# A change to a kernel

A Trainium2 kernel in raw Bass. Each change is traced through the code before it is run; then its result is given, and at the end why.

## The inputs

From the reference program:

~~~python
kernel_name = 'mk_perceiver_d2_seqx_r4_52f1ef'
~~~

The reference program's inputs, by name, type and shape:

~~~text
x: float32 [8, 64, 256]
ctx_1024: float32 [8, 1024, 256]
mask_BxSxS2_bk0: bool [8, 64, 1024]
L0_xattn_Wq: float32 [256, 256]
L0_xattn_Wkv: float32 [512, 256]
L0_xattn_Wo: float32 [256, 256]
L0_xattn_nbias: float32 [1]
L0_attn_W_B: float32 [256, 256]
L0_attn_b_B: float32 [256]
L0_attn_W_C: float32 [256, 256]
L0_attn_b_C: float32 [256]
L0_attn_W_dt1: float32 [256, 64]
L0_attn_b_dt1: float32 [64]
L0_attn_W_dt2: float32 [64, 256]
L0_attn_b_dt2: float32 [256]
L0_attn_omega_base: float32 [256]
L0_attn_D: float32 [256]
L0_attn_W_out: float32 [256, 256]
L0_attn_b_out: float32 [256]
L0_ffn_q_w: float32 [256, 256]
L0_ffn_q_b: float32 [256]
L0_ffn_k_w: float32 [256, 128]
L0_ffn_k_b: float32 [128]
L0_ffn_v_w: float32 [256, 128]
L0_ffn_v_b: float32 [128]
L0_ffn_o_w: float32 [256, 256]
L0_ffn_o_b: float32 [256]
L0_ffn_router_w: float32 [256, 8]
L0_ffn_router_b: float32 [8]
L0_ffn_w1: float32 [8, 256, 512]
L0_ffn_b1: float32 [8, 512]
L0_ffn_w2: float32 [8, 512, 256]
L0_ffn_b2: float32 [8, 256]
L1_xattn_w_q: float32 [256, 1024]
L1_xattn_w_k: float32 [256, 1024]
L1_xattn_w_v: float32 [256, 1024]
L1_xattn_w_o: float32 [1024, 256]
L1_attn_Wq: float32 [256, 512]
L1_attn_bq: float32 [512]
L1_attn_Wk: float32 [256, 512]
L1_attn_bk: float32 [512]
L1_attn_Wv: float32 [256, 512]
L1_attn_bv: float32 [512]
L1_attn_Wo: float32 [512, 256]
L1_attn_bo: float32 [256]
L1_attn_alpha: float32 [8, 64]
L1_attn_aug_param: float32 [1, 8, 64]
L1_attn_ln_scale: float32 [256]
L1_attn_ln_bias: float32 [256]
L1_ffn_Wg: float32 [256, 8]
L1_ffn_bg: float32 [8]
L1_ffn_W1: float32 [8, 256, 1024]
L1_ffn_b1: float32 [8, 1024]
L1_ffn_W2: float32 [8, 1024, 256]
L1_ffn_b2: float32 [8, 256]
~~~

## The kernel

This version passes the check below. Parts that the changes do not touch are left out, as marked.

~~~python
import concourse.bass as bass
from concourse import mybir
from contextlib import ExitStack
F32 = mybir.dt.float32
F32R = mybir.dt.float32r
BF16 = mybir.dt.bfloat16
U8 = mybir.dt.uint8
ALU = mybir.AluOpType
ACT = mybir.ActivationFunctionType
AX = mybir.AxisListType.X
P = 128
B, T, D = 8, 64, 256
NT = B * T
TT = NT // P
DC = D // P
# ... lines 16 to 20 left out
def bc(ap, axis, n):
    v = ap.unsqueeze(axis)
    shape = list(v.shape)
    shape[axis] = n
    return v.broadcast_to(shape)
# ... lines 26 to 35 left out
    def step(ins, wait=True):
# ... lines 37 to 41 left out
class Core:
    def __init__(self, nc, ctx):
        self.nc, self.ctx, self.sems = nc, ctx, []
        self.x = self.sb("resid", [P, TT, D])
        self.xn = self.sb("xn", [P, TT, D])
        self.xnT = self.sb("xnT", [P, DC, NT])
        self.ident = self.sb("ident", [P, P])
        self.stats = self.sb("stats", [P, TT, 6])
        self.meanvar = self.sb("meanvar", [P, TT, 2])
        self.vareps = self.sb("vareps", [P, TT])
        self.std = self.sb("std", [P, TT])
        self.rstd = self.sb("rstd", [P, TT])
        self.newton = self.sb("newton", [P, TT])
        self.psum = ctx.enter_context(nc.psum_tensor("ps", [P, 4096], F32))
        self.ps = [self.psum[:, 1024 * i:1024 * i + 1024] for i in range(4)]
    def sb(self, name, shape, dt=F32, ctx=None):
        return (ctx or self.ctx).enter_context(self.nc.sbuf_tensor(name, shape, dt))
    def sem(self, name):
        s = self.nc.alloc_semaphore(name=name)
        self.sems.append(s)
        return s
    def retire_sems(self):
        old, self.sems = self.sems, []
        return old
    def warm(self, bank, count):
        for _ in range(count):
# ... lines 68 to 70 left out
class Norm:
    def __init__(self, core, tag):
        self.c = core
        self.var = core.sem(tag + "_ln_var")
        self.std = core.sem(tag + "_ln_std")
        self.xn = core.sem(tag + "_xn_ready")
        self.xnT_psum = core.sem(tag + "_xnT_psum")
        self.xnT = core.sem(tag + "_xnT_ready")
    def vector_stats(self, step, src, first=0):
# ... lines 80 to 84 left out
    def vector_norm(self, eng, step, src, dst, eps, ready, first=0):
# ... lines 86 to 99 left out
    def vector(self, eng, step, first=0):
# ... lines 101 to 138 left out
def xattn0(core, x_d, ctxT_d, maskT_d, wqT_d, wkvT_d, woT_d, nbias_d):
    nc = core.nc
    H, HD = 16, 16
    HC = P // HD
    RT, HR = 4, 2
    NU, NP = 4, 4
# ... lines 145 to 147 left out
    with ExitStack() as ctx:
        sb = lambda name, shape, dt=F32: core.sb("a_" + name, shape, dt, ctx)
        sem = lambda name: core.sem("a_" + name)
        wq = sb("wq", [P, DC, D])
# ... lines 152 to 185 left out
        o_ready, y_psum, x_out = sem("o_ready"), sem("y_psum"), sem("x_out")
        split_count = lambda b, c: 2 * DC + DC * (b - 1) + c + 1
        norm = Norm(core, "a")
# ... lines 189 to 192 left out
        block = ctx.enter_context(nc.Block())
# ... lines 194 to 222 left out
        def _(pool):
            g = nc.gpsimd
            step = stepper(pool, pool_step)
            step(g.memset(ident[:], 0.0))
            g.affine_select(out=ident[:], in_=ident[:], compare_op=ALU.not_equal, fill=1.0, base=0,
                            pattern=[[-1, P]], channel_multiplier=1).then_inc(ident_ready, 1)
            step(g.memset(headmask[:], 1.0))
            step(g.affine_select(out=headmask[:], in_=headmask[:], compare_op=ALU.is_ge, fill=0.0,
                                 base=0, pattern=[[-HD, HC]], channel_multiplier=1))
            step(g.affine_select(out=headmask[:], in_=headmask[:], compare_op=ALU.is_ge, fill=0.0,
                                 base=HD - 1, pattern=[[HD, HC]], channel_multiplier=-1))
            step(g.tensor_tensor(halfmask[:], headmask[:, 0:HC // 2], headmask[:, HC // 2:HC], ALU.add))
            g.tensor_tensor(pairmask[:], halfmask[:, 0:2], halfmask[:, 2:4], ALU.add).then_inc(const, 1)
            step(g.memset(spread[:], 0.0))
            g.affine_select(out=spread[:], in_=spread[:], compare_op=ALU.not_equal, fill=1.0, base=-HD,
                            pattern=[[-32, 4], [0, 32]], channel_multiplier=1).then_inc(const, 1)
            g.memset(wo[:], 0.0).then_inc(wo_zero, 1)
            for i in range(2):
                g.memset(v[i][:, :, :, HD:2 * HD], 1.0).then_inc(v_ones, 1)
# ... lines 242 to 335 left out
        def _(dve):
# ... lines 337 to 378 left out
            def residual(j):
                dve.wait_ge(y_psum, j + 1)
                V.tensor_tensor(x[:, 2 * j:2 * j + 2, :], x[:, 2 * j:2 * j + 2, :],
                                core.bank(4 + j).rearrange("p (j d) -> p j d", d=D), ALU.add).then_inc(x_out, 1)
# ... lines 383 to 410 left out
            dve.wait_ge(x_out, 1)
# ... lines 412 to 416 left out
        def _(pe):
# ... lines 418 to 443 left out
            def scores(n):
# ... lines 445 to 450 left out
                for c in range(DC):
                    first = 256 * (n % 2) + P * c
                    for r in range(RT):
                        rows = slice(32 * r, 32 * r + 32)
# ... lines 455 to 499 left out
            pe.wait_ge(norm.xnT, DC)
# ... lines 501 to 542 left out
def memory0(core, a):
# ... lines 544 to 548 left out
    with ExitStack() as ctx:
        sb = lambda name, shape, dt=F32: core.sb("b_" + name, shape, dt, ctx)
        sem = lambda name: core.sem("b_" + name)
        wB, wC, wout = sb("wB", [P, DC, D]), sb("wC", [P, DC, D]), sb("wout", [P, DC, D])
        wdt1, wdt2, bdt1 = sb("wdt1", [P, DC, RANK]), sb("wdt2", [RANK + 1, D]), sb("bdt1", [RANK, 1])
        rows = sb("rows", [P, 3, D])
# ... lines 555 to 577 left out
        y_psum, base_ready, x_out = sem("y_psum"), sem("base_ready"), sem("x_out")
        norm = Norm(core, "b")
        x, xn, xnT = core.x, core.xn, core.xnT
        part = lambda v, h: v[:, 2 * h:2 * h + 2, :]
        sums = lambda i, h: core.bank(i + h).rearrange("p (j d) -> p j d", d=D)
        block = ctx.enter_context(nc.Block())
        @block.sync
        def _(sp):
            for dst, src in ((skip, "D"), (omega, "omega_base")):
                sp.dma_start(dst[:], a["L0_attn_" + src].partition_broadcast(P)).then_inc(e_in, 16)
            sp.dma_start(wdt1[:], a["L0_attn_W_dt1"].rearrange("(c p) o -> p c o", p=P)).then_inc(dt_in, 16)
            sp.dma_start(wdt2[0:RANK, :], a["L0_attn_W_dt2"]).then_inc(dt_in, 16)
            sp.dma_start(wdt2[RANK:RANK + 1, :], a["L0_attn_b_dt2"].partition_broadcast(1)).then_inc(dt_in, 16)
            sp.dma_start(bdt1[:], a["L0_attn_b_dt1"]).then_inc(dt_in, 16)
            for i, src in enumerate(("B", "C", "out")):
                sp.dma_start(rows[:, i, :], a["L0_attn_b_" + src].partition_broadcast(P)).then_inc(rows_in, 16)
            for w, src, done in ((wB, "B", b_in), (wC, "C", c_in), (wout, "out", o_in)):
                sp.dma_start(w[:], a["L0_attn_W_" + src].rearrange("(c p) o -> p c o", p=P)).then_inc(done, 16)
        @block.gpsimd
        def _(pool):
# ... lines 598 to 613 left out
            pool.wait_ge(norm.xn, TT)
# ... lines 615 to 645 left out
        def _(dve):
# ... lines 647 to 649 left out
            def softplus(h):
# ... lines 651 to 657 left out
                V.tensor_tensor(part(poly, h), part(poly, h), bc(omega[:], 1, 2), ALU.mult).then_inc(w_ready, 1)
# ... lines 659 to 696 left out
            V.tensor_tensor(part(x, 0), part(base, 0), sums(2, 0), ALU.add).then_inc(x_out, 1)
            dve.wait_ge(y_psum, TT)
            V.tensor_tensor(part(x, 1), part(base, 1), sums(2, 1), ALU.add).then_inc(x_out, 1)
# ... lines 700 to 773 left out
class Gate:
    def __init__(self, core, ctx, tag, top, scale):
        self.c, self.top, self.scale, self.tag = core, top, scale, tag
        sb = lambda name, shape: core.sb(tag + name, shape, F32, ctx)
        self.rw, self.rb = sb("_gate_w", [P, DC, E]), sb("_gate_b", [P, E])
        self.tri = sb("_gate_tri", [P, E, E])
        self.mx, self.sm = sb("_gate_max", [P, TT]), sb("_gate_sum", [P, TT])
        self.p, self.w = sb("_gate_p", [P, TT, E]), sb("_gate_wt", [P, TT, E])
        self.gt, self.eq = sb("_gate_gt", [P, TT, E, E]), sb("_gate_eq", [P, TT, E, E])
        self.rank = sb("_gate_rank", [P, TT, E])
        self.wT = sb("_gate_wT", [E, NT])
        sem = lambda name: core.sem(tag + "_gate_" + name)
        self.inn, self.const = sem("in"), sem("const")
        self.logits, self.shifted, self.exp = sem("logits"), sem("shifted"), sem("exp")
        self.weights, self.wT_psum, self.wT_ready = sem("weights"), sem("wT_psum"), sem("wT_ready")
    def sync(self, sp, w, b):
        sp.dma_start(self.rw[:], w.rearrange("(c p) e -> p c e", p=P)).then_inc(self.inn, 16)
        sp.dma_start(self.rb[:], b.partition_broadcast(P)).then_inc(self.inn, 16)
    def gpsimd(self, step):
        g = self.c.nc.gpsimd
        step(g.memset(self.tri[:], 1.0))
        g.affine_select(out=self.tri[:], in_=self.tri[:], compare_op=ALU.is_gt, fill=0.0, base=0,
                        pattern=[[1, E], [-1, E]], channel_multiplier=0).then_inc(self.const, 1)
    def vector(self, dve, step):
        V = self.c.nc.vector
# ... lines 799 to 805 left out
        V.tensor_tensor(p[:], p[:], bc(self.mx[:], 2, E), ALU.subtract).then_inc(self.shifted, 1)
# ... lines 807 to 826 left out
        last.then_inc(self.weights, 1)
        dve.wait_ge(self.weights, 1)
    def scalar(self, act):
        A = self.c.nc.scalar
# ... lines 831 to 840 left out
class Experts:
    LAG, RH, RG = 2, 4, 4
    def __init__(self, core, ctx, tag, gate, hidden, func, in_ready, in_count):
        self.c, self.tag, self.gate, self.func = core, tag, gate, func
        self.F, self.NF = hidden, hidden // P
        self.in_ready, self.in_count = in_ready, in_count
        sb = lambda name, shape, dt=F32: core.sb(tag + name, shape, dt, ctx)
        NF, HF = self.NF, self.NF // 2
        self.HF = HF
        self.w1 = [sb(f"_w1_{i}", [P, DC, HF * P]) for i in range(2)]
# ... lines 851 to 853 left out
        self.b1, self.b2 = sb("_b1", [P, E, NF]), sb("_b2", [E, D])
# ... lines 855 to 857 left out
        sem = lambda name: core.sem(tag + "_" + name)
        self.b_in = sem("b_in")
        self.inn = [sem(f"part{i}_in") for i in range(4)]
# ... lines 861 to 870 left out
    def load(self, sp, e, i, w1_d, w2_d):
        rows = self.HF * P
# ... lines 873 to 880 left out
    def sync_first(self, sp, w1_d, b1_d, w2_d, b2_d):
        for i in (0, 2):
            self.load(sp, 0, i, w1_d, w2_d)
        sp.dma_start(self.b1[:], b1_d.rearrange("p (e f) -> p e f", e=E)).then_inc(self.b_in, 16)
        sp.dma_start(self.b2[:], b2_d).then_inc(self.b_in, 16)
        for i in (1, 3):
            self.load(sp, 0, i, w1_d, w2_d)
    def sync(self, sp, w1_d, w2_d):
        with sp.Fori(1, E) as e:
            for i in (0, 2, 1, 3):
                sp.wait_ge(self.hi[i], e)
                sp.wait_ge(self.lo[i], e)
                self.load(sp, e, i, w1_d, w2_d)
# ... lines 894 to 900 left out
    def gpsimd(self, pool):
        def body(e):
            self.low(pool, e, 0)
            self.low(pool, e, 2)
            self.low(pool, e, 1)
            self.low(pool, e, 3)
        with pool.Fori(1, E) as e:
            body(e)
    def wait_slot(self, engine, sem, e, f, ring):
        wait_if_positive(engine, sem, self.NF * e + f + 1 - ring)
    def high(self, act, e, i):
        raw, (hi, _) = self.parts()[i]
        NF, HF = self.NF, self.HF
# ... lines 914 to 916 left out
        self.c.nc.scalar.copy(hi[:], raw[:]).then_inc(self.hi[i], 1)
# ... lines 918 to 920 left out
    def scalar(self, act, inT):
        A, NF = self.c.nc.scalar, self.NF
        def body(e):
            for f in range(NF):
# ... lines 925 to 932 left out
                A.copy(self.hp[0][:, f % self.RG, :], self.h[:, f % self.RH, :]).then_inc(self.h_hi, 1)
# ... lines 934 to 938 left out
        A.copy(self.inp[0][:], inT[:]).then_inc(self.in_hi, 1)
# ... lines 940 to 943 left out
        A.copy(self.gate.wT[:], self.c.bank(0)[0:E, :]).then_inc(self.gate.wT_ready, 1)
    def vector(self, dve, step, inT):
        V, x = self.c.nc.vector, self.c.x
# ... lines 947 to 982 left out
    def tensor(self, pe):
        t, NF, HF = self.c.nc.tensor, self.NF, self.HF
        def first(e, f):
# ... lines 986 to 1019 left out
        pe.wait_ge(self.gate.weights, 1)
# ... lines 1021 to 1032 left out
class Mixture:
    def __init__(self, core, ctx, tag, top, hidden, func, scale, in_ready, weights):
        self.c, self.tag = core, tag
        self.rw, self.rb, self.w1, self.b1, self.w2, self.b2 = weights
        self.gate = Gate(core, ctx, tag, top, scale)
        self.experts = Experts(core, ctx, tag, self.gate, hidden, func, in_ready, DC)
        self.pool_step, self.dve_step = core.sem(tag + "_pool_step"), core.sem(tag + "_dve_step")
# ... lines 1040 to 1047 left out
    def run(self, inT, norm, finished):
        with self.c.nc.Block() as block:
            @block.sync
            def _(sp):
                self.experts.sync(sp, self.w1, self.w2)
            @block.gpsimd
            def _(pool):
                self.c.nc.clear_and_free_semaphores(finished)
                self.experts.gpsimd(pool)
            @block.scalar
            def _(act):
                if norm:
                    norm.scalar(act)
                self.experts.scalar(act, inT)
            @block.vector
            def _(dve):
                step = stepper(dve, self.dve_step)
                if norm:
                    norm.vector(dve, step)
                self.experts.vector(dve, step, inT)
            @block.tensor
            def _(pe):
                if norm:
                    norm.tensor(pe)
                self.gate.tensor_logits(pe, inT)
                self.experts.tensor(pe)
                self.c.warm(0, 5)
def ffn0(core, a):
    nc = core.nc
    finished = core.retire_sems()
    H, HD = 16, 8
    HP = H // 2
    ROWS = 32
    HR = ROWS // HD
    NR = P // ROWS
    with ExitStack() as ctx:
        sem = lambda name: core.sem("c_" + name)
        mlaT = core.sb("c_mlaT", [P, DC, NT], F32, ctx)
        mlaT_ready = sem("mlaT_ready")
        mixture = Mixture(core, ctx, "d", 2, 4 * P, ACT.Gelu, 0.3, mlaT_ready,
                          [a["L0_ffn_" + n] for n in ("router_w", "router_b", "w1", "b1", "w2", "b2")])
        norm = Norm(core, "c")
        x, xn, xnT = core.x, core.xn, core.xnT
        with ExitStack() as inner:
            sb = lambda name, shape, dt=F32: core.sb("c_" + name, shape, dt, inner)
            wq, wk, wv = (sb(n, [P, DC, P]) for n in ("wq", "wk", "wv"))
# ... lines 1094 to 1117 left out
            def _(sp):
                for dst, src, done in ((wk, a["L0_ffn_k_w"], k_in), (wq, a["L0_ffn_q_w"], q_in),
                                       (wv, a["L0_ffn_v_w"], v_in)):
                    sp.dma_start(dst[:], src.rearrange("(c p) o -> p c o", p=P)).then_inc(done, 16)
                for dst, src, done in ((bk, "k_b", k_in), (bq, "q_b", q_in), (bv, "v_b", o_in), (bo, "o_b", o_in)):
                    sp.dma_start(dst[:], a["L0_ffn_" + src]).then_inc(done, 16)
                sp.dma_start(wo[:], a["L0_ffn_o_w"][0:P, :]).then_inc(o_in, 16)
                mixture.prepare_sync(sp)
            @block.gpsimd
            def _(pool):
# ... lines 1128 to 1142 left out
                pool.wait_ge(norm.xn, TT)
                g.tensor_tensor(x[:], x[:], xn[:], ALU.add).then_inc(x_hs, 1)
                mixture.prepare_gpsimd(pool)
            @block.scalar
            def _(act):
# ... lines 1148 to 1161 left out
                def turned(j):
                    for half in range(2):
# ... lines 1164 to 1166 left out
                        A.copy(pT[:, j % 2, 512 * half:512 * half + 512], core.bank(4 + half)).then_inc(pT_ready, 1)
# ... lines 1168 to 1178 left out
                def values(b):
                    act.wait_ge(v_psum, b + 1)
                    for g in range(2):
                        half = slice(T * g, T * g + T)
                        A.copy(vd[half, 4 * b:4 * b + 4, :, g, 0:HD], vp(b)[half, :, :, g, :]).then_inc(vd_ready, 1)
# ... lines 1184 to 1228 left out
            def _(pe):
# ... lines 1230 to 1241 left out
                def scores(j):
# ... lines 1243 to 1245 left out
                    for second, tiles in enumerate((((0, 0), (0, 2), (1, 1), (1, 3)), ((0, 1), (0, 3), (1, 0), (1, 2)))):
                        if second == 1:
                            pe.wait_ge(s_first, NR * (j + 1))
                        for g, r in tiles:
                            b, rows = 2 * j + g, slice(ROWS * r, ROWS * r + ROWS)
# ... lines 1251 to 1294 left out
                project(2, wk).then_inc(k_psum, 1)
                pe.wait_ge(q_in, 32)
                project(3, wq).then_inc(q_psum, 1)
# ... lines 1298 to 1317 left out
                output(0)
# ... lines 1319 to 1325 stand in the diff
    NG = HP // 2
    x, xn, xnT = core.x, core.xn, core.xnT
    with ExitStack() as ctx:
        qc = core.sb("e_qc", [P, DC, B, H * T], F32, ctx)
# ... lines 1330 to 1336 left out
        qb = [core.sb("e_qb_" + n, [P, DC, H * T], F32R, ctx) for n in ("hi", "lo")]
# ... lines 1338 to 1342 left out
        norm = Norm(core, "e")
# ... lines 1344 to 1353 left out
        def act_queries(b, half):
            cols = slice(HALF * P * half, HALF * P * (half + 1))
            nc.scalar.copy(qb[0][:, :, cols], queries_of(b, half)).then_inc(qb_hi, 1)
# ... lines 1357 to 1393 left out
            last.then_inc(s_psum, 1)
# ... lines 1395 to 1401 stand in the diff
            q_psum, q_hi, q_lo = sem("q_psum"), sem("q_hi"), sem("q_lo")
# ... lines 1403 to 1405 left out
            EARLY = 22
            @block.sync
            def _(sp):
                sp.dma_start(wq[:], a["L1_xattn_w_q"].rearrange("(c p) o -> p c o", p=P)).then_inc(wq_in, 16)
                sp.dma_start(wk[:], a["L1_xattn_w_k"].rearrange("(p r) d -> r p d", r=P)).then_inc(wk_in, 16)
                load_features(sp, 0)
                load_keys(sp, 0)
            @block.gpsimd
            def _(pool):
                nc.clear_and_free_semaphores(finished)
                for i in range(2):
                    pool.wait_ge(wk_hi, i + 1)
                    ps = slice(HALF * i, HALF * (i + 1))
                    nc.gpsimd.tensor_tensor(wk2[1][:, ps, :], wk[:, ps, :], wk2[0][:, ps, :].bitcast(F32),
                                            ALU.subtract).then_inc(wk_lo, 1)
                pool_features(pool, 0)
# ... lines 1422 to 1425 left out
            def _(act):
                def high(p):
                    act.wait_ge(q_psum, p + 1)
                    nc.scalar.copy(q2[0][:, p, :], core.bank(2 + p % 2)).then_inc(q_hi, 1)
# ... lines 1430 to 1434 left out
                for p in range(HP):
                    high(p)
                    if p < 2:
                        act.wait_ge(wk_in, 16)
                        ps = slice(HALF * p, HALF * (p + 1))
                        nc.scalar.copy(wk2[0][:, ps, :], wk[:, ps, :]).then_inc(wk_hi, 1)
                    elif p < 4:
                        act.wait_ge(t_in, 16)
                        nc.scalar.copy(cT[0][:, p - 2, :], rawT[:, p - 2, :]).then_inc(t_hi, 1)
# ... lines 1444 to 1452 left out
            def _(dve):
                norm.vector(dve, stepper(dve, dve_step), TT)
                for p in range(HP):
                    dve.wait_ge(q_hi, p + 1)
                    nc.vector.tensor_tensor(q2[1][:, p, :], core.bank(2 + p % 2), q2[0][:, p, :].bitcast(F32),
                                            ALU.subtract).then_inc(q_lo, 1)
                for half in range(2):
                    for u in range(H * half + 1, H * (half + 1), 2):
                        dve.wait_ge(c_psum, u + 1)
                        nc.vector.tensor_scalar(into(u), core.bank(4 + u % NB).rearrange("p (b q) -> p b q", b=B),
                                                HD ** -0.5, None, ALU.mult).then_inc(c_dve, 1)
                        if u == EARLY + 1:
                            dve_maximum(dve, 0, 0)
                        if u == EARLY + 7:
                            dve_divide(dve, 0, 0)
                    dve.wait_ge(c_dve, HP * (half + 1))
                    dve_queries(dve, 0, half)
            @block.tensor
            def _(pe):
                def unit(u):
# ... lines 1473 to 1476 left out
                    rows = slice(HD * (h % 2), HD * (h % 2) + HD)
                    product3(nc, core.bank(4 + u % NB), [w[rows, h // 2, c * P:(c + 1) * P] for w in wk2],
                             [q[rows, h // 2, :] for q in q2], True, True).then_inc(c_psum, 1)
# ... lines 1480 to 1496 left out
        with ExitStack() as inner:
# ... lines 1498 to 1508 left out
            y_psum, x_out, x_stats = sem("y_psum"), sem("x_out"), sem("x_stats")
            block = inner.enter_context(nc.Block())
            @block.sync
            def _(sp):
                for b in range(1, B):
                    sp.wait_ge(t_hi, 2 * b)
                    sp.wait_ge(t_lo, 4 * b)
                    load_features(sp, b)
                    sp.wait_ge(n_hi, 2 * b)
                    sp.wait_ge(n_lo, 4 * b)
# ... lines 1519 to 1526 stand in the diff
                        pool.wait_ge(n_hi, 2 * b + i // 2 + 1)
                        nc.gpsimd.tensor_tensor(cN[1][:, ks, :], raw[:, ks, :], cN[0][:, ks, :].bitcast(F32),
                                                ALU.subtract).then_inc(n_lo, 1)
                keys(0)
                with pool.Fori(1, B) as b:
                    pool_features(pool, b)
                    keys(b)
                pool.wait_ge(wo_hi, 1)
                nc.gpsimd.tensor_tensor(wo2[1], wo[:], wo2[0].bitcast(F32), ALU.subtract).then_inc(wo_lo, 1)
            @block.scalar
            def _(act):
                def context_features(b):
                    act.wait_ge(t_in, 16 * b + 16)
                    wait_if_positive(act, s_psum, HP * b)
                    for c in range(DC):
                        nc.scalar.copy(cT[0][:, c, :], rawT[:, c, :]).then_inc(t_hi, 1)
                def context_keys(b):
                    act.wait_ge(n_in, 16 * b + 16)
                    wait_if_positive(act, o_psum, HP * b)
                    for i in range(2):
                        ks = slice(KT // 2 * i, KT // 2 * (i + 1))
                        nc.scalar.copy(cN[0][:, ks, :], raw[:, ks, :]).then_inc(n_hi, 1)
# ... lines 1549 to 1564 left out
                def attended(p):
                    act.wait_ge(v_psum, p + 1)
                    nc.scalar.copy(o2[0][:, p % 4, :], core.bank(p % 4)).then_inc(oT_act, 1)
                def batch(b):
# ... lines 1569 to 1595 left out
                    else:
                        act.wait_ge(v_in, 32)
                        nc.scalar.copy(wo2[0], wo[:]).then_inc(wo_hi, 1)
# ... lines 1599 to 1607 left out
            def _(dve):
# ... lines 1609 to 1644 left out
                for j in range(TT + 1):
                    if j < TT:
                        dve.wait_ge(y_psum, j + 1)
                        nc.vector.tensor_tensor(x[:, j, :], x[:, j, :], core.bank(4 + j)[:, 0:D], ALU.add
                                                ).then_inc(x_out, 1)
                    if j >= 1:
                        dve.wait_ge(x_out, j)
# ... lines 1652 to 1732 left out
def attn1(core, a, mixture):
    nc = core.nc
    H, HD = 8, 64
# ... lines 1736 to 1738 left out
    x, xn, xnT = core.x, core.xn, core.xnT
    with ExitStack() as ctx:
        sb = lambda name, shape, dt=F32: core.sb("h_" + name, shape, dt, ctx)
        sem = lambda name: core.sem("h_" + name)
        wq, wk, wv = (sb(n, [P, DC, H * HD]) for n in ("wq", "wk", "wv"))
# ... lines 1744 to 1766 left out
        y_psum, x_out, rest_ready, x_stats = sem("y_psum"), sem("x_out"), sem("rest_ready"), sem("x_stats")
        last_ready = sem("last_ready")
        norm, norm2 = Norm(core, "h"), Norm(core, "i")
        Y = lambda j: core.bank(Y_BANKS[j])[:, 0:D]
        block = ctx.enter_context(nc.Block())
        @block.sync
        def _(sp):
            def load(dst, src, sem):
                sp.dma_start(dst[:], a["L1_attn_" + src].rearrange("(c p) o -> p c o", p=P)).then_inc(sem, 16)
            load(wq, "Wq", q_in)
            for dst, src in ((bq, "bq"), (bk, "bk"), (bv, "bv"), (alpha, "alpha"), (aug, "aug_param")):
                sp.dma_start(dst[:], a["L1_attn_" + src]).then_inc(w_in, 16)
            load(wk, "Wk", k_in)
            load(wv, "Wv", v_in)
            load(wo, "Wo", o_in)
            for dst, src in ((bo, "bo"), (lns, "ln_scale"), (lnb, "ln_bias")):
                sp.dma_start(dst[:], a["L1_attn_" + src].partition_broadcast(P)).then_inc(end_in, 16)
            mixture.prepare_sync(sp)
        WEIGHTS = 16 * 5
        @block.gpsimd
        def _(pool):
# ... lines 1788 to 1795 left out
            g.affine_select(out=sel[:], in_=sel[:], compare_op=ALU.is_ge, fill=0.0, base=HD - 1,
                            pattern=[[-2 * HD, HC], [HD, H]], channel_multiplier=-1).then_inc(const, 1)
# ... lines 1798 to 1808 left out
            pool.wait_ge(norm.xn, TT)
            g.tensor_tensor(x[:], x[:], bc(lnb[:], 1, TT), ALU.add).then_inc(x_biased, 1)
# ... lines 1811 to 1816 left out
        def _(act):
# ... lines 1818 to 1829 left out
            for c in range(HC):
                act.wait_ge(v_psum, c + 1)
                A.activation(v[:, c, :], core.bank(6 + c % 2), ACT.Identity, bias=bv[:, c:c + 1]).then_inc(v_ready, 1)
                if c == 0:
                    act.wait_ge(atT_psum, 1)
                    A.copy(atT[:], core.bank(1)[0:H, :]).then_inc(atT_ready, 1)
            norm2.scalar_std(act)
        @block.vector
        def _(dve):
# ... lines 1839 to 1852 left out
            V.tensor_tensor(at[:], lg, bc(mx[:], 2, H), ALU.subtract).then_inc(shifted, 1)
# ... lines 1854 to 1856 left out
            V.tensor_tensor(at[:], at[:], bc(sm[:], 2, H), ALU.mult).then_inc(at_ready, 1)
# ... lines 1858 to 1880 left out
            for j in range(TT + 1):
                if j < TT:
                    V.scalar_tensor_tensor(x[:, j, :], y[:, j, :], core.rstd[:, j:j + 1], x[:, j, :], ALU.mult, ALU.add
                                           ).then_inc(x_out, 1)
                if j >= 1:
                    dve.wait_ge(x_out, j)
# ... lines 1887 to 1889 left out
        def _(pe):
# ... lines 1891 to 1936 left out
            for c in range(HC):
# ... lines 1938 to 1941 left out
                for j in range(TT):
                    last = t.matmul(Y(j), prod[:, c, j * P:(j + 1) * P], wo[:, c, :], start=False, stop=c == HC - 1,
                                    skip_group_check=True)
# ... lines 1945 to 1956 stand in the diff
        self.EXTRA = (NT - 1) // self.BS
        self.NB = E + self.EXTRA
# ... lines 1959 to 1965 stand in the diff
        self.slots = sb("_slots", [P, 2 * P * self.NG])
        self.rows = sb("_rows", [P, self.NP])
        self.order, self.first = sb("_order", [P, E]), sb("_first", [P, E])
        self.steps, self.index = sb("_steps", [P, self.EXTRA]), sb("_index", [P, self.EXTRA])
        self.tri, self.one = sb("_tri", [P, P], BF16), sb("_one", [P, P], BF16)
        self.eye, self.ones = sb("_eye", [P, P], BF16), sb("_ones", [P, P])
# ... lines 1972 to 1978 stand in the diff
        one = slice(e, e + 1) if isinstance(e, int) else bass.ds(e, 1)
        i = k % self.RING
        sp.dma_start(self.w1[i][:], self.w1_d[one, :, :].rearrange("o (c p) f -> (o p) c f", p=P)
                     ).then_inc(self.w1_in[i], 16)
    def load_w2(self, sp, k, e):
        one = slice(e, e + 1) if isinstance(e, int) else bass.ds(e, 1)
        i = k % self.RING
        sp.dma_start(self.w2[i][:], self.w2_d[one, :, :].rearrange("o (f p) d -> (o p) f d", p=P)
                     ).then_inc(self.w2_in[i], 16)
    def load_b1(self, sp, k, e):
        one = slice(e, e + 1) if isinstance(e, int) else bass.ds(e, 1)
        p, first = k // 2, self.BS * (k % 2)
        i = p % (self.RING // 2)
        if k == self.NB - 1:
            for half in range(2):
                cols = slice(self.F // 2 * half, self.F // 2 * (half + 1))
                sp.dma_start(self.b1[i][self.BS * half:self.BS * (half + 1), 0:self.F // 2],
# ... lines 1996 to 1998 left out
        sp.dma_start(self.b1[i][first:first + self.BS, :],
# ... lines 2000 to 2003 left out
    def prepare_sync(self, sp):
# ... lines 2005 to 2011 stand in the diff
    CONSTANTS = 10
    def prepare_gpsimd(self, pool):
# ... lines 2014 to 2017 left out
        step(g.iota(self.rows[:], [[P, self.NP]], base=0, channel_multiplier=1, **exact))
        g.iota(self.order[:], [[1, E]], base=-E, channel_multiplier=0, **exact).then_inc(self.const, 1)
        g.iota(self.first[:], [[-self.BS, E]], base=(E - 1) * self.BS, channel_multiplier=0, **exact).then_inc(self.const, 1)
# ... lines 2021 to 2034 left out
    def run(self):
        core, nc, norm, tag = self.c, self.c.nc, self.norm, self.tag
        x, xn, xnT = core.x, core.xn, core.xnT
        NP, NG, NF, RING, EXTRA, BS = self.NP, self.NG, self.NF, self.RING, self.EXTRA, self.BS
# ... lines 2039 to 2042 left out
        with ExitStack() as ctx:
            sb = lambda name, shape, dt=F32: core.sb(tag + name, shape, dt, ctx)
            sem = lambda name: core.sem(tag + "_" + name)
# ... lines 2046 to 2052 left out
            mx, sm, top = sb("_mx", [P, TT]), sb("_sm", [P, TT]), sb("_top", [P, TT])
# ... lines 2054 to 2059 left out
            slot = sb("_slot", [P, TT])
# ... lines 2061 to 2064 left out
            diag, slotrow = sb("_diag", [P, TT, P]), sb("_slotrow", [P, NT])
            xg = [sb(f"_xg{i}", [P, DC, 2 * P]) for i in range(2)]
# ... lines 2067 to 2072 stand in the diff
            counts, mineT_psum, mineT_ready = sem("counts"), sem("mineT_psum"), sem("mineT_ready")
            expert_ready, diag_ready = sem("expert_ready"), sem("diag_ready")
            row_psum, row_ready = sem("row_psum"), sem("row_ready")
            perm_ready, permT_ready = sem("perm_ready"), sem("permT_ready")
# ... lines 2077 to 2083 stand in the diff
            acc = lambda j: core.bank(5 + j // 2)[:, D * (j % 2):D * (j % 2) + D]
            block = ctx.enter_context(nc.Block())
            @block.sync
            def _(sp):
                def reload(p, experts):
                    sp.wait_ge(h_psum, 2 * (p - RP + 1))
                    for k, e in zip(self.blocks(p), experts):
                        self.load_w1(sp, k, e)
# ... lines 2092 to 2097 left out
                sp.dma_start(self.b2[:], self.b2_d).then_inc(self.b_in, 16)
                for k in range(self.EARLY - 2, RING):
                    if k >= self.EARLY:
                        self.load_w1(sp, k, k)
                    self.load_b1(sp, k, k)
                    if k >= self.EARLY:
# ... lines 2104 to 2106 left out
                for p in range(E // 2, NP):
                    reload(p, chosen[2 * p - E:2 * p - E + 2])
                rows = self.out_d.rearrange("(j p) d -> p j d", p=P)
                for i in range(2):
# ... lines 2111 to 2116 stand in the diff
                norm.scalar(act)
                act.wait_ge(norm.xn, TT)
                A.copy(xs[0][:], xn[:]).then_inc(xs_hi, 1)
# ... lines 2120 to 2122 left out
                A.copy(mineT[:], y_bank[0:E, :]).then_inc(mineT_ready, 1)
                act.wait_ge(row_psum, 1)
                A.copy(slotrow[:], route_bank).then_inc(row_ready, 1)
                def turned(n):
                    act.wait_ge(hT_psum, n + 1)
                    if n >= 2:
                        act.wait_ge(y_psum, n - 1)
# ... lines 2130 to 2137 stand in the diff
                        act.wait_ge(h_biased, n + 1)
                        A.activation(h[n % 2][:], h[n % 2][:], ACT.Silu).then_inc(h_ready, 1)
# ... lines 2140 to 2143 left out
                high(NP - 1)
            @block.vector
            def _(dve):
# ... lines 2147 to 2150 left out
                V.tensor_tensor(xs[1][:], xn[:], xs[0][:].bitcast(F32), ALU.subtract).then_inc(xs_lo, 1)
# ... lines 2152 to 2157 left out
                V.tensor_tensor(lg[:], lg[:], bc(mx[:], 2, E), ALU.subtract).then_inc(shifted, 1)
                dve.wait_ge(shifted, 1)
                step(V.scalar_tensor_tensor(cand[:], lg[:], 0.0, bc(self.order[:], 1, TT), ALU.is_ge, ALU.mult))
                step(V.tensor_reduce(best[:], cand[:], AX, ALU.min))
                V.tensor_tensor(mine[:], bc(self.order[:], 1, TT), bc(best[:], 2, E),
# ... lines 2163 to 2165 left out
                step(V.tensor_tensor(more[:], bc(total, 2, EXTRA), bc(self.steps[:], 1, E), ALU.is_gt))
# ... lines 2167 to 2169 left out
                step(V.scalar_tensor_tensor(jump[:], first_x[:], float(BS), self.first[:], ALU.mult, ALU.add))
                step(V.scalar_tensor_tensor(over[:], rank, float(BS), bc(jump[:], 1, TT), ALU.is_ge, ALU.mult))
                step(V.tensor_tensor(over[:], over[:], rank, ALU.add))
                dve.wait_ge(mine_ready, 1)
                step(V.tensor_tensor(over[:], over[:], mine[:], ALU.mult))
# ... lines 2175 to 2180 stand in the diff
                    for j in range(TT):
                        V.tensor_scalar(perm[g % 2][:, j, :], self.slots[:, 2 * P * g:2 * P * g + 2 * P],
                                        slot[:, j:j + 1], None, ALU.is_equal).then_inc(perm_ready, 1)
                def gathered(g):
                    dve.wait_ge(g_psum, g + 1)
                    if g >= 2:
# ... lines 2187 to 2194 stand in the diff
                for j in range(TT):
                    V.tensor_scalar(diag[:, j, :], core.ident[:], slot[:, j:j + 1], None,
                                    ALU.mult).then_inc(diag_ready, 1)
                step(V.tensor_tensor(before[:], bc(last_x[:], 1, EXTRA), bc(self.index[:], 2, E), ALU.is_le))
# ... lines 2199 to 2202 left out
                step(V.reduce_max(top[:], ex[:], AX))
                step(V.reciprocal(sm[:], sm[:]))
                step(V.tensor_tensor(top[:], top[:], sm[:], ALU.mult))
# ... lines 2206 to 2212 stand in the diff
                    if i == 0:
                        dve.wait_ge(self.b1_in[p % RP], 32 * (p // RP) + 32)
                    if n >= 2:
                        dve.wait_ge(hT_psum, n - 1)
                    V.tensor_tensor(h[n % 2][:], h_bank(n), self.b1[p % RP][:, 4 * P * i:4 * P * i + 4 * P], ALU.add
                                    ).then_inc(h_biased, 1)
                def low(p):
                    dve.wait_ge(y_hi, p + 1)
                    V.tensor_tensor(y[p % 2][1][:], y_bank[:, 0:D], y[p % 2][0][:].bitcast(F32), ALU.subtract
                                    ).then_inc(y_lo, 1)
# ... lines 2223 to 2238 stand in the diff
            @block.tensor
            def _(pe):
# ... lines 2241 to 2243 left out
                for j in range(TT):
                    for c in range(DC):
                        last = t.matmul(route_bank[:, j * E:(j + 1) * E], xnT[:, c, j * P:(j + 1) * P],
# ... lines 2247 to 2273 left out
                def hidden(n):
                    p, i = n // 2, n % 2
                    if i == 0:
                        pe.wait_ge(xg_ready, p // 2 + 1)
                        for k in self.blocks(p):
                            pe.wait_ge(self.w1_in[k % RING], 16 * (k // RING) + 16)
                    if n >= 2:
                        pe.wait_ge(h_biased, n - 1)
                    for c in range(DC):
                        for side in range(2):
                            k, part = (2 * p, side) if alone(p) else (2 * p + side, i)
                            first, at = P * (p % 2) + BS * (k % 2), BS * side
# ... lines 2286 to 2298 left out
                def output(n):
                    p, i = n // 2, n % 2
                    pe.wait_ge(hT_ready, n + 1)
# ... lines 2302 to 2309 stand in the diff
                            at = BS * side
                            last = t.matmul(y_bank[at:at + BS, 0:D], hT[n % 2][:, f, at:at + BS],
                                            self.w2[k % RING][:, 4 * part + f, :], start=i == 0 and f == 0,
# ... lines 2313 to 2324 stand in the diff
                gather(0)
# ... lines 2326 to 2329 left out
                def bias():
                    pe.wait_ge(mineT_ready, 1)
                    pe.wait_ge(self.b_in, 16)
                    for j in range(TT):
                        t.matmul(acc(j), mineT[:, j * P:(j + 1) * P], self.b2[:], start=False, stop=False,
                                 skip_group_check=True)
                for p in range(NP):
# ... lines 2337 to 2340 left out
                    else:
                        for n in steps(p - 1):
# ... lines 2343 to 2349 stand in the diff
                for n in steps(NP - 1):
# ... lines 2351 to 2360 stand in the diff
    with ExitStack() as ctx:
        core = Core(nc, ctx)
        xattn0(core, a["x"], a["ctxT"], a["maskT"], a["L0_xattn_Wq"], a["L0_xattn_Wkv"], a["L0_xattn_Wo"],
# ... lines 2364 to 2371 stand in the diff
    ctx, mask = a.pop("ctx_1024"), a.pop("mask_BxSxS2_bk0")
# ... lines 2373 to 2397 left out
~~~

## The check

Each version is built for the chip and then run in the instruction-level simulator with its race detector on. The run must end, and the outputs must be finite and agree with the reference within bounds. A version can fail by a data race, a semaphore race, a deadlock, NaN or inf, wrong values, a read of memory that it has not written, or a refusal by the build. The simulator fills memory that was never written with NaN and refuses most reads of bytes that still belong to an earlier tile. The race detector takes semaphore waits and drains, with what follows from them, as order. Queue order serves between TensorE's matmuls and transposes, except in the row-tile case below; on another engine it does not order a compute instruction's write after an earlier compute instruction's read, whatever the distance. It also counts as data races, when nothing orders them, two engines on one PSUM bank and 32-partition quadrant, reads included; two matmuls from different row tiles of one tiling mode into one bank and quadrant; and two Pool instructions in which different Q7 cores both read or both write the same 16 partitions, the cores being counted from each operand's start partition. A wait on an engine's compute instruction covers its earlier compute instructions. Most reads of SBUF or PSUM bytes last written under another tensor's name are refused, padding included.

## Change 1, to the kernel above

~~~diff
--- before.py
+++ after.py
@@ -1319,7 +1319,7 @@
                 turn(TT - 1)
                 output(1)
         mixture.run(mlaT, None, finished)
-def xattn1(core, a, finished):
+def xattn1(core, a, finished, early):
     nc = core.nc
     H, HD = 16, 64
     HP = H // 2
@@ -1395,7 +1395,7 @@
         with ExitStack() as inner:
             sb = lambda name, shape, dt=F32: core.sb("e_" + name, shape, dt, inner)
             sem = lambda name: core.sem("e_" + name)
-            wq, wk = sb("wq", [P, DC, H * HD]), sb("wk", [P, HP, D])
+            wq, wk = early.w1, sb("wk", [P, HP, D])
             wk2 = [sb("wk_" + n, [P, HP, D], F32R) for n in ("hi", "lo")]
             q2 = [sb("q_" + n, [P, HP, NT], F32R) for n in ("hi", "lo")]
             wq_in, wk_in, wk_hi, wk_lo = sem("wq_in"), sem("wk_in"), sem("wk_hi"), sem("wk_lo")
@@ -1519,8 +1519,10 @@
                     load_keys(sp, b)
                 sp.dma_start(wv[:], a["L1_xattn_w_v"].rearrange("(c p) o -> p c o", p=P)).then_inc(v_in, 16)
                 sp.dma_start(wo[:], a["L1_xattn_w_o"].rearrange("(h p) o -> p h o", p=P)).then_inc(v_in, 16)
+                early.sync(sp)
             @block.gpsimd
             def _(pool):
+                early.gpsimd()
                 def keys(b):
                     for i in range(4):
                         ks = slice(KT // 4 * i, KT // 4 * (i + 1))
@@ -1945,12 +1947,31 @@
                     if c == HC - 1:
                         last.then_inc(y_psum, 1)
             core.warm(2, 19)
+class Ahead:
+    SLOTS = 8 * P
+    DIRECT = 2
+    def __init__(self, core, tag, w1_d):
+        self.c, self.w1_d = core, w1_d
+        self.w1 = core.sb(tag + "_w1_0", [P, DC, 8 * P])
+        self.zero = core.sb(tag + "_zero", [P, D])
+        self.y_rows = core.nc.dram_tensor(tag + "_y_rows", (self.SLOTS, D), F32).ap()
+        sem = lambda name: core.sem(tag + "_" + name)
+        self.w1_in, self.zeroed, self.zero_out = sem("w1_0_in"), sem("zeroed"), sem("zero_out")
+    def gpsimd(self):
+        self.c.nc.gpsimd.memset(self.zero[:], 0.0).then_inc(self.zeroed, 1)
+    def sync(self, sp):
+        sp.dma_start(self.w1[:], self.w1_d[0, :, :].rearrange("(c p) f -> p c f", p=P)).then_inc(self.w1_in, 16)
+        sp.wait_ge(self.zeroed, 1)
+        first = self.SLOTS - self.DIRECT * P
+        sp.dma_start(self.y_rows[first:, :].rearrange("(i p) d -> p i d", p=P),
+                     bc(self.zero[:], 1, self.DIRECT)).then_inc(self.zero_out, 16)
+    ZEROS = 16
 class Routed:
     RING = 8
     EARLY = 6
     BS = 64
-    def __init__(self, core, ctx, tag, weights, norm, out_d):
-        self.c, self.tag, self.norm, self.out_d = core, tag, norm, out_d
+    def __init__(self, core, ctx, tag, weights, norm, out_d, early):
+        self.c, self.tag, self.norm, self.out_d, self.early = core, tag, norm, out_d, early
         self.rw_d, self.rb_d, self.w1_d, self.b1_d, self.w2_d, self.b2_d = weights
         self.F = 8 * P
         self.NF = self.F // P
@@ -1959,7 +1980,7 @@
         self.NP = (self.NB + 1) // 2
         self.NG = (self.NP + 1) // 2
         sb = lambda name, shape, dt=F32: core.sb(tag + name, shape, dt, ctx)
-        self.w1 = [sb(f"_w1_{i}", [P, DC, self.F]) for i in range(self.EARLY)]
+        self.w1 = [early.w1] + [sb(f"_w1_{i}", [P, DC, self.F]) for i in range(1, self.EARLY)]
         self.w2 = [sb(f"_w2_{i}", [P, self.NF, D]) for i in range(self.EARLY)]
         self.b1 = [sb(f"_b1_{i}", [P, self.F]) for i in range(self.EARLY // 2 - 1)]
         self.rw, self.rb = sb("_gate_w", [P, DC, E]), sb("_gate_b", [P, E])
@@ -1972,7 +1993,7 @@
         sem = lambda name: core.sem(tag + "_" + name)
         self.gate_in, self.b_in, self.const = sem("gate_in"), sem("b_in"), sem("const")
         self.pool_step = sem("pool_step")
-        self.w1_in = [sem(f"w1_{i}_in") for i in range(self.RING)]
+        self.w1_in = [early.w1_in] + [sem(f"w1_{i}_in") for i in range(1, self.RING)]
         self.w2_in = [sem(f"w2_{i}_in") for i in range(self.RING)]
         self.b1_in = [sem(f"b1_{i}_in") for i in range(self.RING // 2)]
     def load_w1(self, sp, k, e):
@@ -2005,7 +2026,8 @@
         sp.dma_start(self.rw[:], self.rw_d.rearrange("(c p) e -> p c e", p=P)).then_inc(self.gate_in, 16)
         sp.dma_start(self.rb[:], self.rb_d.partition_broadcast(P)).then_inc(self.gate_in, 16)
         for k in range(self.EARLY):
-            self.load_w1(sp, k, k)
+            if k > 0:
+                self.load_w1(sp, k, k)
             if k < self.EARLY - 2:
                 self.load_b1(sp, k, k)
             self.load_w2(sp, k, k)
@@ -2067,6 +2089,10 @@
             h = [sb(f"_h{i}", [P, 4 * P]) for i in range(2)]
             hT = [sb(f"_hT{i}", [P, 4, P]) for i in range(2)]
             y = [[sb(f"_y{i}_{n}", [P, D], F32R) for n in ("hi", "lo")] for i in range(2)]
+            whole = [xnT[:, i, 0:D] for i in range(2)]
+            back, place32 = xn, sb("_place32", [P, TT], mybir.dt.uint32)
+            early, VIA = self.early, NP - self.early.DIRECT
+            place_ready, y_out, y_back = sem("place_ready"), sem("y_out"), sem("y_back")
             dve_step = sem("dve_step")
             xs_hi, xs_lo = sem("xs_hi"), sem("xs_lo")
             logits, shifted, exped, mine_ready = sem("logits"), sem("shifted"), sem("exped"), sem("mine_ready")
@@ -2077,7 +2103,7 @@
             g_psum, xg_ready, h_psum, h_biased = sem("g_psum"), sem("xg_ready"), sem("h_psum"), sem("h_biased")
             h_ready, hT_psum, hT_ready, y_psum = sem("h_ready"), sem("hT_psum"), sem("hT_ready"), sem("y_psum")
             y_hi, y_lo, placed = sem("y_hi"), sem("y_lo"), sem("placed")
-            x_out, stored = sem("x_out"), sem("stored")
+            x_out, stored, x_via = sem("x_out"), sem("stored"), sem("x_via")
             gather_bank, y_bank, route_bank = core.bank(0), core.bank(1), core.bank(7)
             h_bank = lambda n: core.bank(2 + n % 2)
             hT_bank = lambda n: core.bank(4 if n % 2 == 0 else 7)
@@ -2111,6 +2137,19 @@
                     sp.wait_ge(x_out, 2 * i + 2)
                     sp.dma_start(rows[:, 2 * i:2 * i + 2, :], x[:, 2 * i:2 * i + 2, :]).then_inc(stored, 16)
                 sp.wait_ge(stored, 32)
+            @block.gpsimd
+            def _(pool):
+                g = nc.gpsimd
+                rows = lambda j: bass.IndirectOffsetOnAxis(ap=place32[:, j:j + 1], axis=0)
+                pool.wait_ge(place_ready, 1)
+                pool.wait_ge(early.zero_out, early.ZEROS)
+                for p in range(VIA):
+                    pool.wait_ge(y_hi, p + 1)
+                    g.dma_start(early.y_rows[P * p:P * p + P, :], whole[p % 2]).then_inc(y_out, 16)
+                pool.wait_ge(y_out, 16 * VIA)
+                pool.wait_ge(xs_lo, 1)
+                for j in range(TT):
+                    g.indirect_dma_start(back[:, j, :], None, early.y_rows, rows(j)).then_inc(y_back, 16)
             @block.scalar
             def _(act):
                 A = nc.scalar
@@ -2130,8 +2169,13 @@
                     A.copy(hT[n % 2][:], hT_bank(n).rearrange("p (f n) -> p f n", f=4)).then_inc(hT_ready, 1)
                 def high(p):
                     act.wait_ge(y_psum, min(2 * p + 2, NCH))
-                    if p >= 2:
-                        act.wait_ge(placed, p - 1)
+                    if p < VIA:
+                        if p >= 2:
+                            act.wait_ge(y_out, 16 * (p - 1))
+                        A.copy(whole[p % 2], y_bank[:, 0:D]).then_inc(y_hi, 1)
+                        return
+                    if p >= VIA + 2:
+                        act.wait_ge(placed, p - VIA - 1)
                     A.copy(y[p % 2][0][:], y_bank[:, 0:D]).then_inc(y_hi, 1)
                 for p in range(NP):
                     for n in steps(p):
@@ -2175,6 +2219,7 @@
                 step(V.reduce_sum(place[:], over[:], AX))
                 step(V.tensor_scalar(best[:], best[:], float(BS), float(E * BS), ALU.mult, ALU.add))
                 step(V.tensor_tensor(slot[:], best[:], place[:], ALU.add))
+                V.tensor_copy(place32[:], slot[:]).then_inc(place_ready, 1)
                 def gather_map(g):
                     if g >= 2:
                         dve.wait_ge(g_psum, g - 1)
@@ -2187,8 +2232,8 @@
                         dve.wait_ge(h_psum, 4 * (g - 1))
                     V.tensor_copy(xg[g % 2][:], gather_bank.rearrange("p (c n) -> p c n", c=DC)).then_inc(xg_ready, 1)
                 def scatter_map(k):
-                    if k >= 2:
-                        dve.wait_ge(placed, k - 1)
+                    if k >= VIA + 2:
+                        dve.wait_ge(placed, k - VIA - 1)
                     V.tensor_scalar(permT[k % 2][:], slotrow[:], self.rows[:, k:k + 1], None,
                                     ALU.is_equal).then_inc(permT_ready, 1)
                 gather_map(0)
@@ -2206,7 +2251,8 @@
                 gathered(0)
                 gather_map(1)
                 dve.wait_ge(row_ready, 1)
-                scatter_map(0)
+                for k in range(VIA, NP):
+                    scatter_map(k)
                 def biased(n):
                     p, i = n // 2, n % 2
                     dve.wait_ge(h_psum, n + 1)
@@ -2223,16 +2269,19 @@
                 for p in range(NP):
                     for n in steps(p):
                         biased(n)
-                    if p >= 1:
+                    if p > VIA:
                         low(p - 1)
                     if p % 2 == 0 and p // 2 + 1 < NG:
                         gathered(p // 2 + 1)
                     if p % 2 == 0 and p // 2 + 2 < NG:
                         gather_map(p // 2 + 2)
-                    if p >= 1:
-                        scatter_map(p)
+                dve.wait_ge(y_back, 16 * TT)
+                for j in range(TT):
+                    V.scalar_tensor_tensor(x[:, j, :], back[:, j, :], top[:, j:j + 1], x[:, j, :], ALU.mult,
+                                           ALU.add).then_inc(x_via, 1)
                 low(NP - 1)
-                dve.wait_ge(placed, NP)
+                dve.wait_ge(x_via, TT)
+                dve.wait_ge(placed, NP - VIA)
                 for j in range(TT):
                     V.scalar_tensor_tensor(x[:, j, :], acc(j), top[:, j:j + 1], x[:, j, :], ALU.mult,
                                            ALU.add).then_inc(x_out, 1)
@@ -2302,8 +2351,10 @@
                     if i == 0:
                         for k in self.blocks(p):
                             pe.wait_ge(self.w2_in[k % RING], 16 * (k // RING) + 16)
-                        if p >= 1:
-                            pe.wait_ge(y_lo, p)
+                        if 1 <= p <= VIA:
+                            pe.wait_ge(y_hi, p)
+                        if p > VIA:
+                            pe.wait_ge(y_lo, p - VIA)
                     for f in range(4):
                         for side in range(2):
                             k, part = (2 * p, side) if alone(p) else (2 * p + side, i)
@@ -2313,12 +2364,12 @@
                                             stop=(i == 1 or alone(p)) and f == 3)
                     last.then_inc(y_psum, 1)
                 def scatter(k):
-                    pe.wait_ge(permT_ready, k + 1)
-                    pe.wait_ge(y_lo, k + 1)
+                    pe.wait_ge(permT_ready, k - VIA + 1)
+                    pe.wait_ge(y_lo, k - VIA + 1)
                     for j in range(TT):
                         for i in range(2):
                             last = t.matmul(acc(j), permT[k % 2][:, j * P:(j + 1) * P], y[k % 2][i][:],
-                                            start=k == 0 and i == 0 and j % 2 == 0, stop=k == NP - 1 and i == 1,
+                                            start=k == VIA and i == 0 and j % 2 == 0, stop=k == NP - 1 and i == 1,
                                             skip_group_check=True)
                     last.then_inc(placed, 1)
                 pe.wait_ge(xs_lo, 1)
@@ -2343,7 +2394,7 @@
                             output(n)
                     for n in steps(p):
                         turn(n)
-                    if p >= 1:
+                    if p > VIA:
                         scatter(p - 1)
                     if p >= 2 and p % 2 == 0 and p // 2 + 1 < NG:
                         gather(p // 2 + 1)
@@ -2351,10 +2402,11 @@
                     output(n)
                 bias()
                 scatter(NP - 1)
-def attn1_ffn1(core, a, out):
+def attn1_ffn1(core, a, out, early):
     with ExitStack() as ctx:
         norm = Norm(core, "j")
-        mixture = Routed(core, ctx, "k", [a["L1_ffn_" + n] for n in ("Wg", "bg", "W1", "b1", "W2", "b2")], norm, out)
+        mixture = Routed(core, ctx, "k", [a["L1_ffn_" + n] for n in ("Wg", "bg", "W1", "b1", "W2", "b2")], norm, out,
+                         early)
         attn1(core, a, mixture)
         mixture.run()
 def program(nc, a, out):
@@ -2364,8 +2416,10 @@
                a["L0_xattn_nbias"])
         memory0(core, a)
         ffn0(core, a)
-        xattn1(core, a, core.retire_sems())
-        attn1_ffn1(core, a, out)
+        finished = core.retire_sems()
+        early = Ahead(core, "k", a["L1_ffn_W1"])
+        xattn1(core, a, finished, early)
+        attn1_ffn1(core, a, out, early)
 def layout(inputs):
     import numpy as np
     a = {k: np.asarray(v) for k, v in inputs.items()}
~~~

### Trace

1. The diff, hunk by hunk.
 - `xattn1` gains `early`; its `wq` becomes `early.w1`, [P, DC, 1024].
 - The second block of `xattn1` gets `early.sync(sp)` and `early.gpsimd()`.
 - `Ahead` holds `w1`, `zero`, DRAM `y_rows` (1024, 256), and the semaphores `w1_in`, `zeroed`, `zero_out`.
 - `Routed` takes `early.w1` and `early.w1_in` as entry 0 and skips `load_w1` for k = 0.
 - `run` adds `whole` (two slices of `xnT`), `back` (`xn`), `place32`, `place_ready`, `y_out`, `y_back`, `x_via`, and a Pool stream with DMAs.
 - `high`, `low`, `scatter_map`, `output` and `scatter` are renumbered from `VIA`; `acc` opens at k == VIA.
 - `attn1_ffn1` and `program` pass `early` along.

2. Sizes. EXTRA = (512 - 1) // 64 = 7. `SLOTS = 8 * P` gives 1024 rows, which matches E = 8: NB = 15, NP = 8, NG = 4, VIA = 6. The line that defines E is left out. Blocks 0 to 5 pass through DRAM rows 0 to 767. `first` = 1024 - 256 = 768, so the zeros fill rows 768 to 1023. Every row is written before the gather.

3. `early.w1` as `wq`. H * HD = 16 * 64 = 1024 columns, so the shape agrees. The first block loads wq there and PE reads it there; W1[0] is loaded in the second block, after the first block ends. The name is the same for every reader. `w1_in` gets 16 once. The first wait is 16 * 0 + 16, and a ring reload for k = 8 would bring 32. The count agrees with the skipped load.

4. Could the early semaphores be cleared? `finished = core.retire_sems()` runs before `Ahead` is built, so they are not in the list that Pool clears in `xattn1`. No printed line retires them later. Both allocations of `Ahead` are made on the core context after the `ffn0` contexts closed. The space total of `xattn1` cannot be formed from printed lines.

5. Zero rows. The Pool memset increments `zeroed`, SP waits for 1, and the DMA source is [P, 2, D] against `p i d`. `zero_out` reaches 16 and Pool waits `early.ZEROS` = 16. `zero` is never rewritten.

6. `place32`. DVE has finished `slot` through `step`, then copies and increments `place_ready`; Pool waits for 1. The values are integers in 0..1023, legal row indices for the indirect DMA on GpSimd, which is where the Trainium skill (DMA page) places indirect DMAs. Rows for blocks 6 and 7 return zeros, and `acc` supplies those tokens.

7. `whole` lies in `xnT`. Does a reader of `xnT` remain when ACT first writes? The router matmuls come earlier in the PE stream, and `high(0)` waits `y_psum` >= 2, a later PE increment. Closed. `back` lies in `xn`: ACT's read precedes `xs_hi`, DVE's read is covered by `pool.wait_ge(xs_lo, 1)`, and PE's transposes precede the outputs behind `y_hi`. Closed.

8. PSUM y bank. For p = 1..6 PE waits `y_hi` >= p, so the ACT copy of p - 1 is finished. `low` no longer reads those. At p = 7 PE waits `y_lo` >= 1, which is `low(6)`, itself after `y_hi` >= 7. Both reads of block 6 are covered.

9. Scatter. `scatter_map(6)` and `scatter_map(7)` fill permT[0] and permT[1]; `permT_ready` is 1, 2 and PE waits 1, 2. `y[0]` and `y[1]` are each used once, so the `placed` waits from k >= 8 never run. `placed` ends at 2 = NP - VIA. PE runs `scatter(6)` at p = 7, then `bias()`, then `scatter(7)`. Only k = 6, i = 0, j = 0 and 2 start banks 5 and 6; j = 1 and 3 find clear bits and overwrite, as the Trainium skill (PSUM page) says of a matmul without the first flag. The sum is right.

10. DVE tail. After `low(6)`, DVE waits `y_back` >= 64. That needs six `y_out` completions, which need `y_hi` up to 6 only. Nothing there waits on `low(7)`, so no cycle. The four `x_via` increments are waited for before the second addition to `x`. The result is x + top*back + top*acc, and `acc` holds the bias once.

11. The Pool stores and ACT's reuse of `whole`. Pool runs for p = 0..5: `pool.wait_ge(y_hi, p + 1)`, then `g.dma_start(..., whole[p % 2]).then_inc(y_out, 16)`. It does not wait on `y_out` in the loop. ACT does `act.wait_ge(y_out, 16 * (p - 1))` for p >= 2, then overwrites `whole[p % 2]`.
 - p = 0: ACT fills whole[0], `y_hi` = 1, Pool issues DMA 0.
 - p = 1: ACT has no `y_out` wait, fills whole[1], `y_hi` = 2, Pool issues DMA 1.
 - p = 2: ACT waits `y_out` >= 16 and means DMA 0. DMA 2 cannot exist before this copy, but DMA 1 can be in flight.

12. Is DMA 1 ordered after DMA 0 by anything? DMA 1 is issued after `y_hi` >= 2. That depends on PE output of block 1 and ACT's copy, neither of which waits for `y_out`. Both go from Pool on one queue. The Trainium skill (DMA page) states that nothing orders DMAs across the 16 engines, and that with two DMAs in flight on one semaphore the wait can pass on increments of the later one; it asks for one semaphore per in-flight slot. So `y_out` >= 16 can be met by a mixture of both while DMA 0 still reads whole[0].

13. Middle and last trips. p = 3 waits 32 with DMAs 1 and 2 possibly open; p = 5 waits 64 with DMAs 3 and 4 open. Each is ambiguous in the same way. Do long matmul phases between the issues settle it? They make the bad case unlikely in time, but a detector that takes only waits and drains as order does not count time. The final `pool.wait_ge(y_out, 16 * VIA)` is a full total and is sound, as is `y_back` at 64.

14. Do the kernel's other DMA waits share the shape? `w1_in[i]` has one semaphore per slot, `v_in` and `stored` are waited for at their totals, and the batch loads `t_in` and `n_in` are reissued only after the previous load was consumed. Only `y_out` takes a partial count with two DMAs open.

15. Weighing. Shapes, rows, PSUM bits, values and deadlock all close. What remains is `y_out`: the wait at 16 * (p - 1) can be met by different increments, first at p = 2. The WAR on `whole[0]` follows from the same defect, and the ambiguous semaphore is met at the wait, before that write. Forecast: a semaphore race, unless the detector grants completion order to one Pool DMA queue.

Verdict before the run: it fails with a semaphore race (chance of passing: 22 in 100).

### Result

The version failed with a semaphore race.

~~~text
SemaphoreRace: Activation (I-7995) waits for semaphore $149 k_y_out >= 16, which can be met by Pool (I-7918) (incremented it to 16) and also by Pool (I-7920) (incremented it to 32): on hardware the wait may pass after either.
~~~

## Trying a fix

Steps 11 and 12 found this: Activation I-7995 is the p = 2 wait for 16, met by Pool's I-7918 (DMA 0) or I-7920 (DMA 1). A repair has to give each slot of `whole` its own semaphore. Step 14 finds no other such wait.

~~~diff
--- before.py
+++ after.py
@@ -2093,5 +2093,6 @@
             back, place32 = xn, sb("_place32", [P, TT], mybir.dt.uint32)
             early, VIA = self.early, NP - self.early.DIRECT
-            place_ready, y_out, y_back = sem("place_ready"), sem("y_out"), sem("y_back")
+            place_ready, y_back = sem("place_ready"), sem("y_back")
+            y_out = [sem(f"y_out{i}") for i in range(2)]
             dve_step = sem("dve_step")
             xs_hi, xs_lo = sem("xs_hi"), sem("xs_lo")
@@ -2146,6 +2147,7 @@
                 for p in range(VIA):
                     pool.wait_ge(y_hi, p + 1)
-                    g.dma_start(early.y_rows[P * p:P * p + P, :], whole[p % 2]).then_inc(y_out, 16)
-                pool.wait_ge(y_out, 16 * VIA)
+                    g.dma_start(early.y_rows[P * p:P * p + P, :], whole[p % 2]).then_inc(y_out[p % 2], 16)
+                for i in range(2):
+                    pool.wait_ge(y_out[i], 16 * ((VIA + 1 - i) // 2))
                 pool.wait_ge(xs_lo, 1)
                 for j in range(TT):
@@ -2172,5 +2174,5 @@
                     if p < VIA:
                         if p >= 2:
-                            act.wait_ge(y_out, 16 * (p - 1))
+                            act.wait_ge(y_out[p % 2], 16 * (p // 2))
                         A.copy(whole[p % 2], y_bank[:, 0:D]).then_inc(y_hi, 1)
                         return
~~~

Each semaphore now has one store open at a time: the store of block p + 2 follows ACT's copy, which follows the wait for block p's store. ACT waits for 16, 16, 32, 32 at p = 2 to 5, and Pool for 48 on each, with VIA = 6. One more semaphore is taken. The main risk is a second fault that the first hid, in the indirect gathers or the reuse of `xn` and `xnT`. Chance of passing: 84 in 100.

The patched version passed the check.

The run confirms that no wait on the store semaphores is ambiguous now, and it showed no second fault in the gathers or the reuse of `xn` and `xnT`; the patched version was not run on a chip. The patch cures the fault, keeps two stores in flight and gives up one more semaphore. "A repair has to give each slot" is too strong: a wait in Pool for the earlier store before the next one would also do.

## Why change 1 failed

The DMA page of the Trainium skill gives the rule: a DMA issued from Pool takes +1 from each of 16 engines that finish independently, so two in flight on one semaphore can fill the count before the earlier is done. Before the change `high` waited on `placed`, raised by PE in queue order, and no y tile left by DMA.

A chip could be harmed (not run): ACT may overwrite `whole[0]` while some DMA engines still read it, leaving wrong rows in `y_rows`.

The trace in hindsight. The forecast was right, and steps 11 and 12 decided it. The recount agrees: with VIA = 6 the failing version waited for 16, 32, 48 and 64 at p = 2 to 5, and for 96 at the end.

Step 2 took E = 8 from the arithmetic because its definition is left out. Step 7 rested partly on unprinted transposes and router lines, step 14 (which the fix leans on) partly on left-out lines such as those of `load_features` and `load_keys`, and step 4 left the space total open.

The result settles the doubt at the end of step 15 for this wait: at 16 on `y_out`, the checker does not take one Pool DMA queue to put DMA 0's increment before DMA 1's. The patched version keeps the row map, the PSUM order and the reuse of `xnT` and `xn`, which clears those for the simulator only.

To carry over. When a change stores from a double buffer by DMA and the refill waits for a partial count, check whether the next slot's DMA can already be in flight on the same semaphore; if so, give each slot its own, or hold the next store until the earlier one is done.
